# GNN edge pipeline: first-layer activations of two edge groups issued together, with SBUF buffers resized to make room

A Trainium2 kernel in Tile, reviewed for correctness before it was run.

## The reference

~~~python
import numpy as np
import jax
import jax.numpy as jnp
def _softmax(x, axis=-1):
    return jax.nn.softmax(x, axis=axis)
def _gelu(x):
    return jax.nn.gelu(x, approximate=True)
def _silu(x):
    return jax.nn.silu(x)
def _sigmoid(x):
    return jax.nn.sigmoid(x)
def _layernorm(x, axis=-1, eps=1e-05):
    m = jnp.mean(x, axis=axis, keepdims=True)
    v = jnp.var(x, axis=axis, keepdims=True)
    return (x - m) / jnp.sqrt(v + eps)
def _scatter_add(tgt, idx, src, axis=0):
    return tgt.at[idx].add(src)
def _segment_sum(src, seg, n):
    return jax.ops.segment_sum(src, seg, n)
kernel_name = 'mk_gnn_resnorm_d1_gnn_r8_42d599'
def setup_inputs(seed: int=0):
    np.random.seed(seed)
    _w = jnp.asarray
    def _rec_inputs():
        import jax
        import jax.numpy as jnp
        _gk = jax.random.key(seed)
        x = -0.000202 + 1 * jax.random.normal(jax.random.fold_in(_gk, 1), (6250, 128), jnp.float32)
        src = jax.random.randint(jax.random.fold_in(_gk, 2), (100000,), 0, 6250, jnp.int32)
        dst = jnp.minimum((6250 * jax.random.uniform(jax.random.fold_in(_gk, 3), (100000,)) ** 2.0).astype(jnp.int32), 49999)
        _o = jnp.argsort(dst, stable=True)
        src = src[_o]
        dst = dst[_o]
        return (x, src, dst)
    x, src, dst = _rec_inputs()
    def _L0_gnn_setup():
        import jax, jax.numpy as jnp
        import numpy as np
        N_NODES = 6250
        N_EDGES = 100000
        NODE_DIM = 128
        HIDDEN = 256
        def _glorot(key, shape):
            fan_in, fan_out = (shape[0], shape[1])
            lim = np.sqrt(6.0 / (fan_in + fan_out)).astype(np.float32)
            return jax.random.uniform(key, shape, jnp.float32, -lim, lim)
        key = jax.random.key(seed)
        ks = jax.random.split(key, 12)
        node_features = jax.random.normal(ks[0], (N_NODES, NODE_DIM), jnp.float32)
        edge_index = jax.random.randint(ks[1], (2, N_EDGES), 0, N_NODES, jnp.int64)
        return {'node_features': node_features, 'edge_index': edge_index, 'Wm1': _glorot(ks[2], (2 * NODE_DIM, HIDDEN)), 'bm1': jnp.zeros((HIDDEN,), jnp.float32), 'Wm2': _glorot(ks[3], (HIDDEN, HIDDEN)), 'bm2': jnp.zeros((HIDDEN,), jnp.float32), 'Wm3': _glorot(ks[4], (HIDDEN, NODE_DIM)), 'bm3': jnp.zeros((NODE_DIM,), jnp.float32), 'Wn1': _glorot(ks[5], (2 * NODE_DIM, HIDDEN)), 'bn1': jnp.zeros((HIDDEN,), jnp.float32), 'Wn2': _glorot(ks[6], (HIDDEN, NODE_DIM)), 'bn2': jnp.zeros((NODE_DIM,), jnp.float32)}
    _L0_gnn_all = _L0_gnn_setup()
    _L0_gnn_in = {k: v for k, v in _L0_gnn_all.items() if k in ('Wm1', 'bm1', 'Wm2', 'bm2', 'Wm3', 'bm3', 'Wn1', 'bn1', 'Wn2', 'bn2')}
    del _L0_gnn_all
    return {'x': x, 'src': src, 'dst': dst, 'L0_gnn_Wm1': _L0_gnn_in['Wm1'], 'L0_gnn_bm1': _L0_gnn_in['bm1'], 'L0_gnn_Wm2': _L0_gnn_in['Wm2'], 'L0_gnn_bm2': _L0_gnn_in['bm2'], 'L0_gnn_Wm3': _L0_gnn_in['Wm3'], 'L0_gnn_bm3': _L0_gnn_in['bm3'], 'L0_gnn_Wn1': _L0_gnn_in['Wn1'], 'L0_gnn_bn1': _L0_gnn_in['bn1'], 'L0_gnn_Wn2': _L0_gnn_in['Wn2'], 'L0_gnn_bn2': _L0_gnn_in['bn2']}
def reference(x, src, dst, L0_gnn_Wm1, L0_gnn_bm1, L0_gnn_Wm2, L0_gnn_bm2, L0_gnn_Wm3, L0_gnn_bm3, L0_gnn_Wn1, L0_gnn_bn1, L0_gnn_Wn2, L0_gnn_bn2):
    import jax
    import jax.numpy as jnp
    def _L0_gnn_ref(node_features, edge_index, Wm1, bm1, Wm2, bm2, Wm3, bm3, Wn1, bn1, Wn2, bn2):
        import jax, jax.numpy as jnp
        import numpy as np
        N_NODES = 6250
        N_EDGES = 100000
        NODE_DIM = 128
        HIDDEN = 256
        def _glorot(key, shape):
            fan_in, fan_out = (shape[0], shape[1])
            lim = np.sqrt(6.0 / (fan_in + fan_out)).astype(np.float32)
            return jax.random.uniform(key, shape, jnp.float32, -lim, lim)
        num_nodes = node_features.shape[0]
        row, col = (edge_index[0], edge_index[1])
        msg_in = jnp.concatenate([node_features[row], node_features[col]], axis=-1)
        h = jax.nn.relu(msg_in @ Wm1 + bm1)
        h = jax.nn.relu(h @ Wm2 + bm2)
        messages = h @ Wm3 + bm3
        agg = jax.ops.segment_sum(messages, col, num_segments=num_nodes)
        count = jax.ops.segment_sum(jnp.ones((messages.shape[0],), messages.dtype), col, num_segments=num_nodes)
        agg = agg / jnp.clip(count, 1.0)[:, None]
        node_in = jnp.concatenate([node_features, agg], axis=-1)
        upd = jax.nn.relu(node_in @ Wn1 + bn1) @ Wn2 + bn2
        return node_features + upd
    edge_index = jnp.stack([src, dst])
    x = _layernorm(x + _L0_gnn_ref(x, edge_index, L0_gnn_Wm1, L0_gnn_bm1, L0_gnn_Wm2, L0_gnn_bm2, L0_gnn_Wm3, L0_gnn_bm3, L0_gnn_Wn1, L0_gnn_bn1, L0_gnn_Wn2, L0_gnn_bn2), axis=-1)
    return x
_drawn_inputs = setup_inputs
def setup_inputs(seed=0):
    import zlib
    import numpy as np
    out = dict(_drawn_inputs(seed))
    spreads = {'L0_gnn_bm1': (0.0, 0.79),
     'L0_gnn_bm2': (0.0, 0.382),
     'L0_gnn_bm3': (0.0, 0.382),
     'L0_gnn_bn1': (0.0, 0.1),
     'L0_gnn_bn2': (0.0, 0.1)}
    factors = {}
    for name, (base, spread) in spreads.items():
        noise = np.random.default_rng([zlib.crc32(name.encode()), seed]).standard_normal(out[name].shape)
        drawn = base * np.exp(spread * noise) if base else spread * noise
        out[name] = jnp.asarray(drawn.astype(out[name].dtype))
    for name, factor in factors.items():
        out[name] = (out[name] * factor).astype(out[name].dtype)
    return out
~~~

## The kernel before

This version passed the check below.

Parts that the change does not touch are left out, as marked.

~~~python
import math
from contextlib import ExitStack
import concourse.bass as bass
import concourse.tile as tile
from concourse import mybir
from concourse.bass import ds
from concourse.masks import make_identity
from concourse._compat import with_exitstack
F32 = mybir.dt.float32
BF16 = mybir.dt.bfloat16
I32 = mybir.dt.int32
AF = mybir.ActivationFunctionType
ALU = mybir.AluOpType
AX = mybir.AxisListType
ENG = mybir.EngineType
PSUM = bass.MemoryType.PSUM
DRAM = bass.MemoryType.DRAM
P = 128
EPS = 1e-5
NONE = 16384
WN = 32
WB = 21
LATE = 6
QUADS = 42 - LATE
HALVES = 54 - LATE
PAIRS = 80 - LATE
XS = 1
B_FIRST = 4
B_EARLY = 8
B_FROM = 10
# ... lines 31 to 48 left out
):
    nc = tc.nc
    N, D = x.shape
    E = src.shape[0]
    H = wm1.shape[1]
    HC = H // P
    GT = 4
    GE = GT * P
    HE = 2 * P
    NG = -(-E // GE)
    NGF = E // GE
    LAST = E - NGF * GE
    LT = -(-LAST // P)
    NT = -(-N // P)
    NTF = N // P
    NPAD = NT * P
    NQ = 2 * WN
    R = NG // 2
    assert D == P and HC == 2 and NG == NGF + 1 and NG == 2 * R and R <= P and NG % 4 == 0
    assert E % 16 == 0 and (N - 1) + N // 16 * WB + WB < NONE
    assert LT == 2 and N < NONE and GT * WN == P and NTF % 4 == 0 and NT == NTF + 1 and B_EARLY % 4 == 0
    assert N - 1 + WB + 1 <= NPAD and 3 * WB + 1 == NQ
    assert QUADS % 2 == 0 and LATE % 2 == 0 and QUADS < HALVES < PAIRS < R - LATE and (PAIRS - QUADS) % 2 == 0
    NACC = N + WN
    LE = LATE * 2 * GE
    GL = NG - 2 * LATE
    assert (E - LE) % 16 == 0 and GL % 4 == 0
    REGIONS = ((0, QUADS, GT), (QUADS, PAIRS, 2), (PAIRS, R - LATE, 1), (R - LATE, R - 2, GT), (R - 2, R, 2))
    wide_of = [n for r0, r1, n in REGIONS for _ in range(2 * (r1 - r0))]
    unit_at, units = [], 0
    for g in range(NG):
        unit_at.append(units)
        units += GT // wide_of[g]
    const = ctx.enter_context(tc.tile_pool(name="const", bufs=1))
    dram = ctx.enter_context(tc.tile_pool(name="dram", bufs=1, space=DRAM))
    srcT = const.tile([P, NG, GT], I32, name="srcT")
    srcX = const.tile([P, 2 * XS, GT], I32, name="srcX")
    srcP = const.tile([P, 4, GT], I32, name="srcP")
    dloc = const.tile([P, NG, GT], F32, name="dloc")
    starts_i = const.tile([WN + 1, NG * GT], I32, name="starts_i")
    tilei, uniti = starts_i[0:1], starts_i[WN:WN + 1]
    morei = const.tile([1, NG], I32, name="morei")
    again_i = const.tile([1, 1], I32, name="again_i")
    RT = 2 * GT
    least = const.tile([R, RT], F32, name="least")
    ints = const.tile([R, RT + 2], I32, name="ints")
    x_sb = const.tile([P, NT, D], F32, name="x_sb")
    xT = const.tile([P, NT * P], F32, name="xT")
    acc = const.tile([P, HC + 1, NACC], F32, name="acc")
    atab = dram.tile([NT * P, H], F32, name="atab")
    btab = dram.tile([NPAD, 3, H], BF16, name="btab")
    reltab = dram.tile([2, NG, HE], BF16, name="reltab")
    dpad = dram.tile([NG * GE], I32, name="dpad")
    basetab = dram.tile([NG * GT], F32, name="basetab")
    idle = const.tile([P, HE], BF16, name="idle")
    nc.vector.memset(idle, 0.0)
    ident = const.tile([P, P], F32, name="ident")
    make_identity(nc, ident)
    iota_n = const.tile([P, 1, WN], F32, name="iota_n")
    nc.gpsimd.iota(iota_n, pattern=[[0, 1], [1, WN]], base=0, channel_multiplier=0,
                   allow_small_or_imprecise_dtypes=True)
    iota_b = const.tile([P, 1, WN], F32, name="iota_b")
    nc.vector.tensor_copy(iota_b, iota_n)
    nc.vector.memset(iota_b[:, :, WB:], 4.0 * NONE)
    row_i = const.tile([P, 1], I32, name="row_i")
    nc.gpsimd.iota(row_i, pattern=[[0, 1]], base=0, channel_multiplier=1)
    in_pairs = const.tile([R, 1], F32, name="in_pairs")
    in_quads = const.tile([R, 1], F32, name="in_quads")
    in_halves = const.tile([R, 1], F32, name="in_halves")
    late = const.tile([R, 1], F32, name="late")
    nc.vector.tensor_scalar(late, row_i[:R], float(R - LATE), None, op0=ALU.is_ge)
# ... lines 120 to 123 left out
    NB = 2 * P
    pieces = [(max(n0, WN), min(n0 + NB, N)) for n0 in range(0, N, NB)] + [(0, WN)]
    def due_row(n1):
        u = math.sqrt(n1 / N)
        return math.ceil((u + 5.5 * math.sqrt(u * (1 - u) / E)) * E / (2 * GE))
    assert due_row(WN) > LATE
    due = [min(due_row(n1), R) - LATE for _, n1 in pieces[:-1]] + [R]
    ended = const.tile([R, 1], F32, name="ended")
    nc.vector.memset(ended, 0.0)
    made = const.tile([R, 1], F32, name="made")
    nc.vector.tensor_scalar(made, row_i[:R], float(P), float(-P - WB - 1), op0=ALU.mult, op1=ALU.add)
    nc.vector.tensor_scalar(made, made, float(B_FIRST * P - WB - 1), float(N - 1), op0=ALU.max, op1=ALU.min)
    p_i = const.tile([P, 1], I32, name="p_i")
    for h in range(2):
# ... lines 138 to 140 left out
    iota_p = const.tile([P, 1], F32, name="iota_p")
    past = const.tile([P, 1], F32, name="past")
# ... lines 143 to 145 left out
    row_of = const.tile([P, 1], F32, name="row_of")
# ... lines 147 to 152 left out
    eps = const.tile([P, 1], F32, name="eps")
    nc.vector.memset(eps, EPS)
    zero = const.tile([P, 1], F32, name="zero")
    nc.vector.memset(zero, 0.0)
    def load_rows(eng, t, edges):
        row = 2 * GE
        last = (E - LE) // row
        for r0, r1, e in ((0, last // 16 * 16, LE), (last // 16 * 16, last, LE + last // 16 * 16 * row), (R - LATE, R, 0)):
# ... lines 161 to 163 left out
    w1 = const.tile([P, 2, H], F32, name="w1")
    w2 = const.tile([P, HC, H], F32, name="w2")
    w3 = const.tile([P, HC, D], F32, name="w3")
    b1 = const.tile([P, HC], F32, name="b1")
    b2 = const.tile([P, HC], F32, name="b2")
    nb2 = const.tile([P, 1, H], F32, name="nb2")
    b3 = const.tile([P, 1], F32, name="b3")
    b23 = const.tile([P, 1], F32, name="b23")
    bu1 = const.tile([P, HC], F32, name="bu1")
    wu1 = const.tile([P, 2, H], F32, name="wu1")
    wu2 = const.tile([P, HC, D], F32, name="wu2")
    bu2 = const.tile([P, 1, D], F32, name="bu2")
    x_flat = x_sb.rearrange("p t d -> p (t d)")
    NH = GT * (H + 1)
    h2s = [x_flat[:, k * NH:(k + 1) * NH].rearrange("p (j h) -> p j h", j=GT) for k in range(4)]
    SPARE = 4 * NH
    assert SPARE + 2 * 3 * H + 2 * H <= NT * P
# ... lines 181 to 187 left out
    def scratch(at, n, p=P):
        return acc_flat[:p, at:at + n]
    x_rows = [scratch(g * GE, GE).rearrange("p (j d) -> p j d", j=GT) for g in range(2 * XS)]
    x_turned = [scratch((2 * XS + k) * GE, GE) for k in range(2)]
    assert (XS + 1) * 2 * GE <= NACC
    AT = 2 * NACC
    dst_f = scratch(AT + 5 * 2 * GE, 2 * GE, R).rearrange("r (s e) -> r s e", s=2)
    BT = 2 * GE * (XS + 1)
    b_more, b_last = (scratch(BT + k * 2 * H, 2 * H).rearrange("p (t h) -> p t h", t=2) for k in range(2))
# ... lines 197 to 199 left out
    def b_term(t0, pbt, bt, rest, last):
        m = min(2, NT - t0)
        i = t0 % 4
        terms = bt[:, i:i + m]
        if not last:
            nc.scalar.copy(terms[:, :, 0], pbt[:, :m])
            nc.vector.tensor_sub(rest[:, :m], pbt[:, :m], terms[:, :, 0])
            return
        nc.scalar.copy(terms[:, :, 1], rest[:, :m])
        nc.vector.tensor_sub(terms[:, :, 2], rest[:, :m], terms[:, :, 1])
        if i + m == 4 or t0 + m == NT:
            n0 = (t0 - i) * P
# ... lines 212 to 231 left out
    ld = edge.enter_context(tc.tile_pool(name="ld", bufs=4, side="right"))
    halves = [slice(h * NQ, (h + 1) * NQ) for h in range(2)]
    def places(q):
        rb = ld.tile([P, 4, HE], BF16, name="places", bufs=2)
        for h, half in enumerate(halves):
            rows = reltab[h, 4 * q:4 * q + 4].rearrange("(o g) e -> o g e", o=1)
            nc.sync.dma_start(rb[half], rows.to_broadcast([NQ, 4, HE]))
        return rb
    with tc.tile_pool(name="prep", bufs=1) as prep, tc.tile_pool(name="pp", bufs=3, space=PSUM) as pp, tc.tile_pool(
        name="pb", bufs=5, space=PSUM
    ) as pb:
        src_i, dst_i = (scratch(AT + k * 2 * GE, 2 * GE, R).bitcast(I32) for k in range(2))
        real, src_f, rel = (scratch(AT + k * 2 * GE, 2 * GE, R) for k in (2, 3, 4))
        assert AT + 6 * 2 * GE <= 3 * NACC
        tail = (E - LE) % (2 * GE)
        HEAD = 2 * XS * GT
        src_h = prep.tile([HEAD, P], I32, name="src_h")
        src_hf = prep.tile([HEAD, P], F32, name="src_hf")
        nc.vector.memset(src_i[64:, tail:], 0)
        nc.vector.memset(dst_i[64:, tail:], NONE)
        with tc.high_priority():
            nc.scalar.dma_start(w1, wm1.rearrange("(k p) h -> p k h", p=P))
            xb = x[:NTF * P, :].rearrange("(b p i) d -> p b i d", p=P, i=4)
            for i0 in (0, 2):
                nc.sync.dma_start(x_sb[:, i0:i0 + 2, :], xb[:, 0, i0:i0 + 2])
            nc.sync.dma_start(src_h, src[LE:LE + HEAD * P].rearrange("(c p) -> c p", p=P))
            nc.vector.tensor_copy(src_hf, src_h)
            t = 4
            for n in (4, 8, 8, 8, 8, 8):
                n = min(n, NTF - t)
                nc.sync.dma_start(x_sb[:, t:t + n, :].rearrange("p (b i) d -> p b i d", i=4),
                                  xb[:, t // 4:(t + n) // 4])
# ... lines 264 to 269 left out
            nc.sync.dma_start(x_sb[:N - NTF * P, NTF, :], x[NTF * P:, :])
        with nc.allow_non_contiguous_dma(reason="a bias, one value a partition"):
            nc.scalar.dma_start(b1, bm1.rearrange("(c p) -> p c", p=P))
        nc.sync.dma_start(nb2[:, 0, :], bm2.rearrange("(o h) -> o h", o=1).to_broadcast([P, H]))
        nc.sync.dma_start(w2, wm2.rearrange("(k p) h -> p k h", p=P))
        nc.vector.memset(xT[:, N:], 0.0)
        most = prep.tile([R, RT], F32, name="most")
        span_i = prep.tile([R, RT], I32, name="span_i")
        more = prep.tile([R, 2, RT], F32, name="more")
        offs = prep.tile([R, 2, RT], F32, name="offs")
        first_of = prep.tile([R, RT], F32, name="first_of")
        worst = prep.tile([R, 2, 2], F32, name="worst")
        def by_tile(ap):
            return ap.rearrange("r (k e) -> r k e", e=P)
        def index_work():
# ... lines 285 to 288 left out
            yield
            nc.vector.tensor_reduce(most, by_tile(real), AX.X, ALU.max)
            yield
            nc.vector.tensor_tensor(most, most, least, op=ALU.max)
            nc.vector.tensor_sub(most, most, least)
            nc.vector.tensor_scalar(span_i, most, 5.0, 0.0, op0=ALU.subtract, op1=ALU.max)
            nc.vector.tensor_scalar(span_i, span_i, 4, None, op0=ALU.logical_shift_right)
            nc.vector.tensor_copy(more[:, 0], span_i)
# ... lines 297 to 308 left out
            yield
            nc.vector.tensor_tensor(by_tile(rel.bitcast(BF16)[:, :2 * GE]), by_tile(dst_i),
                                    first_of.rearrange("r (k o) -> r k o", o=1).to_broadcast([R, RT, P]),
                                    op=ALU.subtract)
            nc.sync.dma_start(reltab.rearrange("h (r s) e -> r s h e", s=2),
                              rel.bitcast(BF16)[:, :2 * GE].rearrange("r (s h e) -> r s h e", s=2, h=2))
            yield
            for s in range(2):
                nc.vector.tensor_copy(src_f[:, s * GE:(s + 1) * GE].rearrange("r (u q e) -> r u q e", u=GT, q=GT),
                                      src_i[:, s * GE:(s + 1) * GE].rearrange("r (q u e) -> r u q e", q=GT, u=GT))
            yield
            over = more[:, 1]
            nc.vector.tensor_add(over, most, quad)
            nc.vector.tensor_add(first_of, most, pair)
            nc.vector.scalar_tensor_tensor(over, over, float(WB - WN), first_of, op0=ALU.add, op1=ALU.max)
            nc.vector.tensor_scalar(over, over, float(WB - 1), None, op0=ALU.subtract)
            nc.vector.scalar_tensor_tensor(over, quad, -1.0, over, op0=ALU.mult, op1=ALU.max)
            nc.vector.scalar_tensor_tensor(over, pair, -1.0, over, op0=ALU.mult, op1=ALU.max)
            nc.vector.tensor_scalar(first_of, least, ended, -1.0, op0=ALU.subtract, op1=ALU.mult)
            nc.vector.tensor_tensor(over, over, first_of, op=ALU.max)
            nc.vector.scalar_tensor_tensor(first_of, most, 1.0 - WN, least, op0=ALU.add, op1=ALU.add)
            nc.vector.scalar_tensor_tensor(over, first_of, late, over, op0=ALU.mult, op1=ALU.max)
            nc.vector.tensor_reduce(worst, more.rearrange("r t (s j) -> r t s j", s=2), AX.X, ALU.max)
            nc.vector.tensor_scalar(worst[:, 1], worst[:, 1], 0.0, 1.0, op0=ALU.max, op1=ALU.min)
            nc.vector.tensor_copy(ints[:, :RT], least)
            nc.vector.scalar_tensor_tensor(ints[:, RT:], worst[:, 0], 1.0, worst[:, 1], op0=ALU.add, op1=ALU.mult)
# ... lines 335 to 347 left out
        BLOCKS = -(-NT // 4)
        a_rows = [scratch(NACC + k * GT * H, GT * H).rearrange("p (i h) -> p i h", i=GT) for k in range(NACC // (GT * H))]
        def heads():
            ph = pp.tile([P, HEAD], F32, name="ph", tag="pp")
# ... lines 352 to 358 left out
        def products(t0, m, k):
            pbt = pb.tile([P, 2, H], F32, name="pbt")
# ... lines 361 to 370 left out
        def turn(t0):
            m = min(4, NT - t0)
            pt = pp.tile([P, 4, P], F32, name="pt", tag="pp")
# ... lines 374 to 381 left out
        def source_columns(s):
            ps = pp.tile([P, GT, R], F32, name="ps", tag="pp")
            for j in range(GT):
                nc.tensor.transpose(ps[:, j, :], src_f[:, s * GE + j * P:s * GE + (j + 1) * P], ident[:R, :R])
            nc.vector.tensor_copy(srcT.rearrange("p (r s) j -> p s j r", s=2)[:, s], ps)
        def x_turn(g):
            px, xt = pp.tile([P, GT * P], F32, name="px", tag="pp"), x_turned[g % 2]
# ... lines 389 to 392 left out
        busy = pp.tile([P, 2, HE], F32, name="busy", tag="pp")
        for k in range(14):
            nc.tensor.matmul(busy[:, k % 2], idle[:, :P], idle, start=True, stop=True)
        turn(0)
        heads()
        for k in range(4):
            nc.tensor.matmul(busy[:, k % 2], idle[:, :P], idle, start=True, stop=True)
        work = index_work()
        early = []
        for i in range(BLOCKS):
            tiles = range(4 * i, min(4 * i + 4, NT), 2)
            rows = a_rows[i % len(a_rows)]
            for n, t0 in enumerate(tiles):
                if n == (i == 0) and i + 1 < BLOCKS:
# ... lines 407 to 428 left out
    def late_loads():
        nc.sync.dma_start(w3, wm3.rearrange("(k p) h -> p k h", p=P))
        nc.sync.dma_start(wu1, wn1.rearrange("(k p) h -> p k h", p=P))
        with nc.allow_non_contiguous_dma(reason="a bias, one value a partition"):
            nc.sync.dma_start(b2, bm2.rearrange("(c p) -> p c", p=P))
            nc.sync.dma_start(b3, bm3.rearrange("(c p) -> p c", p=P))
            nc.sync.dma_start(bu1, bn1.rearrange("(c p) -> p c", p=P))
        nc.sync.dma_start(wu2, wn2.rearrange("(k p) h -> p k h", p=P))
    with edge, tc.tile_pool(name="wk", bufs=2) as wk, tc.tile_pool(name="banks", bufs=8, space=PSUM) as banks:
        h2s.append(wk.tile([P, GT, H + 1], F32, name="h2_more", bufs=1))
        for t in h2s:
            nc.vector.memset(t[:, :, H:], 1.0)
        def bank():
            return banks.tile([P, 2, H], F32, name="bank")
        def flat_bank():
            return bank().rearrange("p t h -> p (t h)")
        def gather(idx):
            ag = ld.tile([P, GT, H], F32, name="rows")
            for j in range(GT):
                nc.gpsimd.indirect_dma_start(
                    out=ag[:, j, :], out_offset=None, in_=atab[:, :],
                    in_offset=bass.IndirectOffsetOnAxis(ap=idx[:, j:j + 1], axis=0))
            return ag
        def fetch(firsts, nk):
            bw = ld.tile([P, 2, H], BF16, name="terms", bufs=6)
            for j in range(0, len(firsts), 2 // nk):
                terms = btab[ds(firsts[j], WB + 1)].rearrange("n c h -> (n c) h")
                nc.sync.dma_start(bw[halves[j // 2], j % 2, :], terms[:NQ])
            return bw
        def hot_rows(rb):
            oht = wk.tile([P, 2, HE], BF16, name="oht")
            nc.vector.tensor_scalar(oht, rb, iota_p, None, op0=ALU.is_equal)
            return oht
        def hot_nodes(dl, ng, iota):
            oh = wk.tile([P, 2, GT, WN], F32, name="oh", bufs=6)
            nc.vector.tensor_tensor(oh[:, :ng].rearrange("p g j n -> p (g j) n"),
                                    iota.to_broadcast([P, ng * GT, WN]),
                                    dl.rearrange("p (j o) -> p j o", o=1).to_broadcast([P, ng * GT, WN]),
                                    op=ALU.is_equal)
            return oh
        quarters = [slice(q * WN, (q + 1) * WN) for q in range(GT)]
        def open_layers(ags, nts, xs=None):
            ph = [bank().rearrange("p g (c e) -> p g c e", c=HC) for _ in range(max(nts))]
            for i, nt in enumerate(nts):
                for c in range(HC):
                    if xs is not None:
                        for q in range(nt):
                            nc.tensor.matmul(ph[q][:, i, c], w1[:, 0, c * P:(c + 1) * P], xs[i][:, q * P:(q + 1) * P],
                                             start=(i == 0 and c == 0), stop=False, skip_group_check=True)
                        continue
                    for u in range(GT):
                        for q in range(nt):
                            nc.tensor.matmul(ph[q][:, i, c, u * WN:(u + 1) * WN],
                                             ags[i][quarters[q], u, c * P:(c + 1) * P],
                                             ident[quarters[q], quarters[q]], is_transpose=True,
                                             start=(i == 0 and c == 0 and u == 0), stop=False, skip_group_check=True)
            return ph
        def first_layer(ph, i, bw, oht, nt, nk):
            for c in range(HC):
                for k in range(2):
                    for h in range(nt // 2):
                        nc.tensor.matmul(ph[2 * h + k][:, i, c], bw[halves[h], k % nk, c * P:(c + 1) * P],
                                         oht[halves[h], k * P:(k + 1) * P], start=False, stop=True,
                                         skip_group_check=True)
            h1 = wk.tile([P, HC, GE], F32, name="h1", bufs=3)
            for q in range(nt):
                for c in range(HC):
                    nc.scalar.activation(h1[:, c, q * P:(q + 1) * P], ph[q][:, i, c], AF.Relu, bias=b1[:, c:c + 1])
            return h1
        def second_layer(h1, h2, nt):
            for j0 in range(0, nt, 2):
                ph2 = bank()
                for j in range(j0, j0 + 2):
                    for c in range(HC):
                        nc.tensor.matmul(ph2[:, j - j0, :], h1[:, c, j * P:(j + 1) * P],
                                         w2[:, c, :], start=(c == 0), stop=(c == HC - 1))
                nc.vector.tensor_tensor(h2[:, j0:j0 + 2, :H], ph2, nb2.to_broadcast([P, 2, H]), op=ALU.max)
                if j0 == 0:
                    add_some()
        def sums(banks):
            pgs = []
            for windows in banks:
                pg = flat_bank()
                for t in range(max(map(len, windows))):
                    for w, tiles in enumerate(windows):
                        oh, h2 = tiles[t]
                        nc.tensor.matmul(pg[w * WN:(w + 1) * WN, :H + 1], oh, h2, start=(t == 0),
                                         stop=(t == len(tiles) - 1), skip_group_check=True)
                pgs.append(pg)
            return pgs
        def part_of(pgs, nts):
            part = wk.tile([P, 2, H + 1], F32, name="part", bufs=1)
            for i, (pg, nt) in enumerate(zip(pgs, nts)):
                nc.scalar.copy(part[:nt * WN, i], pg[:nt * WN, :H + 1])
            return part
        def turned(part, nts):
            pts = [flat_bank()[:, :2 * (HC + 1) * NQ].rearrange("p (g c q) -> p g c q", g=2, q=NQ) for _ in range(2)]
            for i, nt in enumerate(nts):
                for c in range(HC + 1):
                    for h in range(nt // 2):
                        rows = (part[halves[h], i, c * P:(c + 1) * P] if c < HC
                                else part[halves[h], i, H:].to_broadcast([NQ, P]))
# ... lines 531 to 533 left out
        adds = []
        def add_up(pts, firsts, nts):
            for h in range(2):
                for i in range(len(nts)):
                    for j in range(2 * h, min(2 * h + 2, nts[i])):
                        k = j % 2 * WN
                        adds.append((acc[:, :, ds(firsts[i][j], WN)], pts[h][:, i, :, k:k + WN]))
        def add_some(n=GT):
            for window, pt in adds[:n]:
# ... lines 543 to 550 left out
        NP = NG // 2
        NTS = [LT if g == GL - 1 else GT for g in range(NG)]
        st = {}
        def nk_of(g):
            return 1 if g < 2 * HALVES or g >= GL else 2
        def make_hot(p):
            ohts[p] = hot_rows(rels[p // 2][:, 2 * (p % 2):2 * (p % 2) + 2])
            make_nodes(p)
        def make_nodes(p):
            ohs[p] = hot_nodes(dloc[:, 2 * p:2 * p + 2, :].rearrange("p g j -> p (g j)"), 2, iota_n)
        def units_of(g):
            q, n = g // 2, wide_of[g]
            tiles = [(ohs[q][:, g % 2, j, :], h2s[g % len(h2s)][:, j, :]) for j in range(NTS[g])]
            return [tiles[j:j + n] for j in range(0, NTS[g], n)]
        PIECE = -(-NACC // 8)
        clears = [acc[:, c, k * PIECE:min((k + 1) * PIECE, NACC)] for c in reversed(range(HC + 1)) for k in range(8)]
        def clear(n):
            for k in range(n):
                if k % 2:
                    nc.scalar.copy(clears[0], zero.to_broadcast(list(clears[0].shape)))
                else:
                    nc.vector.memset(clears[0], 0.0)
                clears.pop(0)
        def shape_of(k):
            n0, n1 = pieces[k]
            n = 1 if n1 == N or n1 - n0 == WN else 2
            return n1 - n0, n, (n1 - n0) // n
        def strided(ap, k):
            w, n, r = shape_of(k)
            return ap.rearrange("p (n i) -> p i n", i=n)
        def x_of(k):
# ... lines 582 to 585 left out
            part = slice((n0 - at) // 4, (n1 - at) // 4)
            if n1 - n0 == WN:
                return xT[:, at:at + 2 * NB].rearrange("p (q n) -> p q n", q=4)[:, :, part]
            return xT[:, at:at + 2 * NB].rearrange("p (j i n) -> p i j n", j=2, i=2)[:, :, :, part]
# ... lines 590 to 592 left out
        def node_stage(k, apart):
            n0, n1 = pieces[k]
            w, n, r = shape_of(k)
            xr = wk.tile([P, 2, D], F32, name="xr")
# ... lines 597 to 633 left out
            y = wk.tile([P, 2, D], F32, name="y")
            nc.vector.tensor_add(y[:r, :n], xr[:r, :n], pot[:r, :n])
            stats = wk.tile([P, 2, 6], F32, name="stats")
            mv = wk.tile([P, 2, 2], F32, name="mv")
# ... lines 638 to 640 left out
            sd = wk.tile([P, 2], F32, name="sd")
# ... lines 642 to 644 left out
            rs = wk.tile([P, 2], F32, name="rs")
            nc.vector.reciprocal(rs[:r, :n], sd[:r, :n])
            sh = wk.tile([P, 2], F32, name="sh")
            nc.vector.scalar_tensor_tensor(sh[:r, :n], mv[:r, :n, 0], -1.0, rs[:r, :n], op0=ALU.mult, op1=ALU.mult)
            for i in range(n):
                nc.scalar.activation(y[:r, i, :], y[:r, i, :], AF.Identity, bias=sh[:r, i:i + 1], scale=rs[:r, i:i + 1])
            yield
            nc.sync.dma_start(rows_of(out, k), y[:r, :n, :])
        def sources(g):
            return srcP[:, g % 4, :] if g > 4 and g % 2 else srcT[:, g, :]
        def pace(g):
            return srcP[:, g % 4, :], srcT[:, g, :]
        ohs, ohts, rels, jobs = {}, {}, {}, {}
        for r0, r1, n in REGIONS:
            m = GT if n == GT or n == 2 and r1 == PAIRS else 2
# ... lines 660 to 662 left out
        B_STEPS = B_FROM + 2 * (NT - B_EARLY) + 2
        added = {g: at + (3 if at < NG else 1) for at, gs in jobs.items() for k in gs for g in k}
        begins, step = {}, B_STEPS
        for k, r in enumerate(due):
            step = max(step, max(added[g] for g in range(min(2 * r, NG))))
            begins[step] = k
            step += 2
        assert max(begins) < NG + 7
        nodes, terms, rows = [], {}, {}
        def turn_sums(turning, at):
            if turning:
# ... lines 674 to 676 left out
                if at > NG:
                    add_some(len(adds))
        def late_weights():
            late_loads()
            none = wk.tile([16, (NG * GE - E) // 16], I32, name="none", bufs=1)
            nc.vector.memset(none, NONE)
            for to, rows in ((dpad[E - LE:GL * GE], none), (dpad[:E - LE], dst[LE:]), (dpad[GL * GE:], dst[:LE])):
                nc.sync.dma_start(to.rearrange("(p e) -> p e", p=16),
                                  rows if rows is none else rows.rearrange("(p e) -> p e", p=16))
            nc.sync.dma_start(bu2[:, 0, :], bn2.rearrange("(o h) -> o h", o=1).to_broadcast([P, D]))
        def made_weights():
            most_more = wk.tile([1, 1], F32, name="most_more", bufs=1)
            nc.vector.tensor_reduce(most_more, morei, AX.X, ALU.max)
            nc.vector.tensor_scalar(again_i, most_more, 1.0, None, op0=ALU.min)
            pb3 = bank().rearrange("p t h -> p (t h)")[:, :1]
# ... lines 692 to 695 left out
        rels[0] = first_places
        next_four, opened = [], []
        def first_step():
            opened[:] = open_layers(None, NTS[:2], [xts.pop(0), xts.pop(1)])
            ohts[0] = hot_rows(rels[0][:, :2])
            for h in range(2):
                pd = flat_bank()[:, :GT * R].rearrange("p (j r) -> p j r", j=GT)
                for j in range(GT):
                    nc.tensor.transpose(pd[:, j, :], dst_f[:, h, j * P:(j + 1) * P], ident[:R, :R])
                nc.scalar.copy(dloc.rearrange("p (r s) j -> p s j r", s=2)[:, h], pd)
            make_nodes(0)
            for t0, rest in zip(range(B_FIRST, B_EARLY, 2), (b_more, b_last)):
# ... lines 708 to 716 left out
        def node_step(k):
            if k in begins:
                nodes.append(node_stage(begins[k], begins[k] + 2 < len(pieces)))
            nodes[:] = [stage for stage in nodes if next(stage, nodes) is not nodes]
        def job_of(k, turning):
            if k in jobs:
                gs = jobs.pop(k)
                units_now = [[w for i in ks for w in units_of(i)] for ks in gs]
                nws = [len(u) for u in units_now]
                pgs = sums(units_now)
                turning = turn_sums(turning, k)
                turning = part_of(pgs, nws), [ks[0] for ks in gs], nws
            return turning
        for g in range(-4, NG + 14, 2):
            for i in range(g + 4, min(g + 6, NG)):
                terms[i] = fetch(load_bases(tilei[0:1, i * GT:(i + 1) * GT], NTS[i], ENG.SP), nk_of(i))
            if g < -2:
                continue
            if (g + 2) % 4 == 0 and g + 6 < NG:
                rels[(g + 6) // 4] = places((g + 6) // 4)
            if g < 0:
                continue
            if g >= NG:
                turning = turn_sums(turning, g)
            if g == 0:
                first_step()
            if 0 < g < NG:
                opened[:] = open_layers([rows.pop(k) for k in (g, g + 1)], NTS[g:g + 2])
            for k in (g, g + 1):
                if k < NG:
                    s = st[k] = {}
                    s["h1"] = first_layer(opened, k % 2, terms.pop(k), ohts[k // 2][:, k % 2], NTS[k], nk_of(k))
                    if k == 0:
                        next_rows()
                    if k == 2:
                        nc.scalar.copy(*pace(5))
                    if 2 * XS <= k + 2 < NG:
                        rows[k + 2] = gather(sources(k + 2))
            if g + 2 < NG:
                make_hot(g // 2 + 1)
            if g < NG:
                turning = turn_sums(turning, g)
            for k in (g, g + 1):
                if k > NG + 1:
                    turning = turn_sums(turning, k)
                if 0 <= k - 1 < NG:
                    second_layer(st.pop(k - 1)["h1"], h2s[(k - 1) % len(h2s)], NTS[k - 1])
                if k < NG:
                    node_step(k)
                else:
                    turning = job_of(k, turning)
                if k % 2 == 0 and 2 <= k and k + 5 < NG:
                    nc.vector.tensor_copy(*pace(k + 5))
                if k >= NG:
                    node_step(k)
            if g < NG:
                turning = job_of(g, turning)
            if g < 6:
                clear(8)
            if g == 0:
                more_rows()
            t0 = B_EARLY + (g - B_FROM) // 2
# ... lines 779 to 788 left out
            if g == NG + 2:
                with tc.high_priority():
                    again = nc.values_load(
                        again_i[0:1, 0:1], min_val=0, max_val=1,
                        skip_runtime_bounds_check_because="0 or 1, by its computation")
        assert not st and not adds and not jobs and not turning and not clears and not xts and not terms and not rows
        assert not nodes
        turns.close()
        order.close()
        dpad_row = dpad.rearrange("(o e) -> o e", o=1)
        with tc.If(again > 0, preferred_fallthrough_block=True, label="again"):
            with tc.For_i(0, NG, 1) as g:
# ... lines 801 to 803 left out
                dcol = wk.tile([P, GT], I32, name="dcol", bufs=1)
                bcol = wk.tile([P, GT], F32, name="bcol", bufs=1)
                dl = wk.tile([P, GT], F32, name="dl", bufs=1)
                db = wk.tile([P, HE], I32, name="db", bufs=1)
                with nc.allow_non_contiguous_dma(reason="a destination a partition"):
                    nc.sync.dma_start(dcol, dpad[ds(g * GE, GE)].rearrange("(j p) -> p j", p=P))
                for h, half in enumerate(halves):
                    nc.sync.dma_start(db[half], dpad_row[:, ds(g * GE + h * HE, HE)].to_broadcast([NQ, HE]))
                nc.sync.dma_start(bcol, basetab.rearrange("(o t) -> o t", o=1)[:, ds(g * GT, GT)].to_broadcast([P, GT]))
                nc.vector.tensor_sub(dl, dcol, bcol)
                with tc.For_i(0, more, 1):
                    idx = wk.tile([P, GT], I32, name="idx")
                    nc.vector.tensor_copy(idx, srcT[:, ds(g, 1), :].rearrange("p o j -> p (o j)"))
                    pbc = wk.tile([P, 2], F32, name="pbc")
                    for h, half in enumerate(halves):
                        nc.vector.tensor_scalar(pbc[half], bcol[half, 2 * h:2 * h + 2], iota_p[half], None, op0=ALU.add)
                    ti = wk.tile([1, GT], I32, name="ti")
                    nc.vector.tensor_scalar_min(ti, tilei[0:1, ds(g * GT, GT)], float(N - 1))
                    ag, bw = gather(idx), fetch(load_bases(ti, GT, ENG.SP), 2)
                    oht = wk.tile([P, 2, HE], BF16, name="oht")
                    for k in range(2):
                        nc.vector.tensor_scalar(oht[:, 0, k * P:(k + 1) * P], db[:, k * P:(k + 1) * P], pbc[:, k:k + 1],
                                                None, op0=ALU.is_equal)
                    oh = hot_nodes(dl, 1, iota_b)
                    h1 = first_layer(open_layers([ag], [GT]), 0, bw, oht[:, 0], GT, 2)
                    second_layer(h1, h2s[0], GT)
                    part = part_of(sums([[[(oh[:, 0, j, :], h2s[0][:, j, :])] for j in range(GT)]]), [GT])
                    add_up(turned(part, [GT]), [load_bases(ti, GT, ENG.DVE)], [GT])
                    add_some()
                    for t, by in ((tilei[0:1, ds(g * GT, GT)], float(WB)), (bcol, float(WB)), (dl, -float(WB))):
                        nc.vector.tensor_scalar(t, t, by, None, op0=ALU.add)
            for k in range(len(pieces)):
                for _ in node_stage(k, False):
                    pass
_INS = ['x', 'src', 'dst', 'L0_gnn_Wm1', 'L0_gnn_bm1', 'L0_gnn_Wm2', 'L0_gnn_bm2', 'L0_gnn_Wm3',
        'L0_gnn_bm3', 'L0_gnn_Wn1', 'L0_gnn_bn1', 'L0_gnn_Wn2', 'L0_gnn_bn2']
_OUTS = [((6250, 128), 'float32')]
def kernel(**inputs):
    import numpy as _np
    import concourse.bacc as _bacc
# ... lines 844 to 848 left out
    for name in _INS:
        a = _np.ascontiguousarray(inputs[name])
        arrays[f"in_{name}_dram"] = a
        args.append(nc.dram_tensor(f"in_{name}_dram", a.shape, _mybir.dt.from_np(a.dtype), kind="ExternalInput").ap())
    for i, (shape, dtype) in enumerate(_OUTS):
        dt = _mybir.dt.from_np(_np.dtype(dtype))
        args.append(nc.dram_tensor(f"out_{i}_dram", shape, dt, kind="ExternalOutput").ap())
    with _tile.TileContext(nc) as tc:
        kernel_body(tc, *args)
    r = _run(nc, [arrays], core_ids=[0])
    got = tuple(r.results[0][f"out_{i}_dram"] for i in range(len(_OUTS)))
    return got[0]
~~~

## The change

The first-layer ReLUs of two neighbouring edge groups are merged. Each ScalarE instruction now covers the same tile and feature chunk of both groups in one PSUM bank, which halves the count of fixed per-instruction costs. `first_layer` keeps only the matmuls, and a new `first_relus` evacuates the pair into one larger `h1` tile with a view per group. The space comes from a bf16 `dloc`, one `oh` buffer fewer, and `idle` moving into the short-lived preparation pool.

~~~diff
--- before.py
+++ after.py
@@ -83,9 +83,9 @@
     dram = ctx.enter_context(tc.tile_pool(name="dram", bufs=1, space=DRAM))
     srcT = const.tile([P, NG, GT], I32, name="srcT")
     srcX = const.tile([P, 2 * XS, GT], I32, name="srcX")
     srcP = const.tile([P, 4, GT], I32, name="srcP")
-    dloc = const.tile([P, NG, GT], F32, name="dloc")
+    dloc = const.tile([P, NG, GT], BF16, name="dloc")
     starts_i = const.tile([WN + 1, NG * GT], I32, name="starts_i")
     tilei, uniti = starts_i[0:1], starts_i[WN:WN + 1]
     morei = const.tile([1, NG], I32, name="morei")
     again_i = const.tile([1, 1], I32, name="again_i")
@@ -99,10 +99,8 @@
     btab = dram.tile([NPAD, 3, H], BF16, name="btab")
     reltab = dram.tile([2, NG, HE], BF16, name="reltab")
     dpad = dram.tile([NG * GE], I32, name="dpad")
     basetab = dram.tile([NG * GT], F32, name="basetab")
-    idle = const.tile([P, HE], BF16, name="idle")
-    nc.vector.memset(idle, 0.0)
     ident = const.tile([P, P], F32, name="ident")
     make_identity(nc, ident)
     iota_n = const.tile([P, 1, WN], F32, name="iota_n")
     nc.gpsimd.iota(iota_n, pattern=[[0, 1], [1, WN]], base=0, channel_multiplier=0,
@@ -244,8 +242,10 @@
         real, src_f, rel = (scratch(AT + k * 2 * GE, 2 * GE, R) for k in (2, 3, 4))
         assert AT + 6 * 2 * GE <= 3 * NACC
         tail = (E - LE) % (2 * GE)
         HEAD = 2 * XS * GT
+        idle = prep.tile([P, HE], BF16, name="idle")
+        nc.vector.memset(idle, 0.0)
         src_h = prep.tile([HEAD, P], I32, name="src_h")
         src_hf = prep.tile([HEAD, P], F32, name="src_hf")
         nc.vector.memset(src_i[64:, tail:], 0)
         nc.vector.memset(dst_i[64:, tail:], NONE)
@@ -459,9 +459,9 @@
             oht = wk.tile([P, 2, HE], BF16, name="oht")
             nc.vector.tensor_scalar(oht, rb, iota_p, None, op0=ALU.is_equal)
             return oht
         def hot_nodes(dl, ng, iota):
-            oh = wk.tile([P, 2, GT, WN], F32, name="oh", bufs=6)
+            oh = wk.tile([P, 2, GT, WN], F32, name="oh", bufs=5)
             nc.vector.tensor_tensor(oh[:, :ng].rearrange("p g j n -> p (g j) n"),
                                     iota.to_broadcast([P, ng * GT, WN]),
                                     dl.rearrange("p (j o) -> p j o", o=1).to_broadcast([P, ng * GT, WN]),
                                     op=ALU.is_equal)
@@ -489,13 +489,17 @@
                     for h in range(nt // 2):
                         nc.tensor.matmul(ph[2 * h + k][:, i, c], bw[halves[h], k % nk, c * P:(c + 1) * P],
                                          oht[halves[h], k * P:(k + 1) * P], start=False, stop=True,
                                          skip_group_check=True)
-            h1 = wk.tile([P, HC, GE], F32, name="h1", bufs=3)
-            for q in range(nt):
+        def first_relus(ph, nts):
+            n = len(nts)
+            h1 = wk.tile([P, HC, 2, GE], F32, name="h1")
+            for q in range(max(nts)):
                 for c in range(HC):
-                    nc.scalar.activation(h1[:, c, q * P:(q + 1) * P], ph[q][:, i, c], AF.Relu, bias=b1[:, c:c + 1])
-            return h1
+                    m = sum(q < nt for nt in nts)
+                    nc.scalar.activation(h1[:, c, :m, q * P:(q + 1) * P], ph[q][:, :m, c], AF.Relu,
+                                         bias=b1[:, c:c + 1])
+            return [h1[:, :, i] for i in range(n)]
         def second_layer(h1, h2, nt):
             for j0 in range(0, nt, 2):
                 ph2 = bank()
                 for j in range(j0, j0 + 2):
@@ -743,25 +747,26 @@
             if 0 < g < NG:
                 opened[:] = open_layers([rows.pop(k) for k in (g, g + 1)], NTS[g:g + 2])
             for k in (g, g + 1):
                 if k < NG:
-                    s = st[k] = {}
-                    s["h1"] = first_layer(opened, k % 2, terms.pop(k), ohts[k // 2][:, k % 2], NTS[k], nk_of(k))
+                    first_layer(opened, k % 2, terms.pop(k), ohts[k // 2][:, k % 2], NTS[k], nk_of(k))
                     if k == 0:
                         next_rows()
                     if k == 2:
                         nc.scalar.copy(*pace(5))
                     if 2 * XS <= k + 2 < NG:
                         rows[k + 2] = gather(sources(k + 2))
+            if g < NG:
+                st[g], st[g + 1] = first_relus(opened, NTS[g:g + 2])
             if g + 2 < NG:
                 make_hot(g // 2 + 1)
             if g < NG:
                 turning = turn_sums(turning, g)
             for k in (g, g + 1):
                 if k > NG + 1:
                     turning = turn_sums(turning, k)
                 if 0 <= k - 1 < NG:
-                    second_layer(st.pop(k - 1)["h1"], h2s[(k - 1) % len(h2s)], NTS[k - 1])
+                    second_layer(st.pop(k - 1), h2s[(k - 1) % len(h2s)], NTS[k - 1])
                 if k < NG:
                     node_step(k)
                 else:
                     turning = job_of(k, turning)
@@ -824,9 +829,11 @@
                     for k in range(2):
                         nc.vector.tensor_scalar(oht[:, 0, k * P:(k + 1) * P], db[:, k * P:(k + 1) * P], pbc[:, k:k + 1],
                                                 None, op0=ALU.is_equal)
                     oh = hot_nodes(dl, 1, iota_b)
-                    h1 = first_layer(open_layers([ag], [GT]), 0, bw, oht[:, 0], GT, 2)
+                    ph = open_layers([ag], [GT])
+                    first_layer(ph, 0, bw, oht[:, 0], GT, 2)
+                    h1, = first_relus(ph, [GT])
                     second_layer(h1, h2s[0], GT)
                     part = part_of(sums([[[(oh[:, 0, j, :], h2s[0][:, j, :])] for j in range(GT)]]), [GT])
                     add_up(turned(part, [GT]), [load_bases(ti, GT, ENG.DVE)], [GT])
                     add_some()
~~~

## The check

The check is the build for the chip, then a run in the instruction-level simulator with its race detector on. The run must end, and the outputs must be finite and agree with the reference within bounds. The ways it can end:

A. it passes
B. a data race: two accesses to the same memory (SBUF, PSUM or DRAM) that nothing orders, a PSUM bank conflict among them
C. a semaphore race: a wait that different increments can meet, or an increment or clear that is not ordered with a wait and can change what the wait sees
D. deadlock or hang: instructions wait on each other for ever, whether the build finds the cycle, the simulator stops, or the run times out
E. NaN or inf turns up in an output or on the way
F. wrong values: finite, but they differ from the reference by more than the check allows
G. a read of memory that was never written or still holds another tile's data, or an access out of bounds
H. the build refuses the kernel: no space, an operand or instruction that the hardware rules do not allow, or a check of the builder such as low-precision accumulation
I. the chip stops the program with an error

## The review, before the run

**SBUF space (least trusted).** `h1` grows from 3 × 4096 B per partition to 2 × 8192 B, so it needs 4096 B more.
- The savings are 1568 B from `dloc` (196·4·2), 1024 B from one `oh` slot and 512 B from `idle`, 3104 B in total. The edge phase therefore needs 992 B more than before.
- The visible constants come to about 145.5 KB after the change, of which `acc` is 75.4 KB and `x_sb` and `xT` are 25.1 KB each. `ld` takes 26.6 KB and the visible `wk` tiles about 35.7 KB.
- The Trainium skill's SBUF page gives about 208 KiB usable, 212,992 B. That leaves roughly 5 KB for any `node_stage` tiles in the lines that are not shown, where the old version left about 6 KB.
- It cannot be closed from the visible code. Three separate small savings look like shaving until it fits, but a refusal for space is the main risk.

**Slots of `h1`.** `first_relus` at trip g allocates the tile for (g, g+1). In the same trip, `second_layer(st.pop(k - 1), ...)` reads group g-1 from the previous tile and group g from this one. The third tile comes at g+2, after the last reader of pair (g-2, g-1). Two slots are enough, and the wait points only to earlier work. Group NG-1 is popped at k = NG, so `assert not st` holds.

**Slots of `oh`, 6 to 5.** Each tile serves one pair. Five `h2s` buffers force the job for groups 4q..4q+3 to run by the end of trip 4q+4. By then `make_hot(g // 2 + 1)` has made pair 2q+3, so pairs 2q..2q+3 are live: four tiles. Five slots do not deadlock.

**PSUM.** `ph` is still one bank per tile q, with both groups inside. All matmuls of a pair now precede its reads. The old order read group 0 between the two groups' matmuls to the same bank. Banks are still allocated in the same order (`open_layers`, `turned`, `second_layer`, `sums`), and `ph` is still live until the second group's last ReLU. `start` flags are unchanged. Tile orders PE against ACT.

**Short group.** `NTS` is 2 only at g = GL - 1 = 183, the odd member of its pair, so nts = [4, 2]. `m = sum(q < nt for nt in nts)` gives 2, 2, 1, 1, and `:m` selects group 0 for q = 2 and 3. That avoids the unwritten half of banks 2 and 3. Unwritten `h1[:, :, 1, 256:]` is never read, because `second_layer` stops at nt = 2. A pair [2, 4] would break this, but none occurs.

**Shapes.** Output `h1[:, c, :m, q*P:(q+1)*P]` and input `ph[q][:, :m, c]` are both [128, m, 128]. The returned view `h1[:, :, i]` is [P, HC, GE], as `second_layer` expects. The `again` path uses nts = [GT], m = 1, and unpacks one view.

**bf16 `dloc`.** It is compared with `iota_n`, 0..31. Integers to 256 are exact in bf16, and larger offsets, padding near 16384 included, stay far outside 0..31 after rounding. `oh` stays F32. Mixed F32 and BF16 tensor inputs already occur in `nc.vector.tensor_sub(rest[:, :m], pbt[:, :m], terms[:, :, 0])`. The `again` loop builds its own F32 `dl` from `dcol` and `bcol`. The ScalarE write goes to SBUF, so the PSUM narrow-write rule does not apply.

**`idle`.** It is memset before the warm-up matmuls into `busy`, which lie inside the `prep` block. No later use is visible. Tile orders reuse of its bytes by `wk`.

**Gather pacing.** `nc.scalar.copy(*pace(5))` now precedes the pair's ReLUs in code order. `gather(sources(5))` still follows it and depends on its data. `terms` keeps six live tiles in six slots and `rows` two in four.

**Numerics.** Each element still gets the same ReLU and bias.

A 84%, B 2%, C 0.5%, D 2%, E 0.5%, F 2%, G 1.5%, H 7%, I 0.5%

Forecast: A

## The result

The version passed the check. It also gave the right result on a Trainium2 chip.

## An earlier try

An earlier version of this change read memory that it had not written, or went out of bounds:

~~~text
RuntimeError: Attempt to read data for psum tensor bank_20280 (id: 1058) accessed memory that's potentially conflicting with
  - bank_20214 (line 442, id: 1051)
~~~

From that version to this one:

~~~diff
--- before.py
+++ after.py
@@ -489,20 +489,20 @@
                     for h in range(nt // 2):
                         nc.tensor.matmul(ph[2 * h + k][:, i, c], bw[halves[h], k % nk, c * P:(c + 1) * P],
                                          oht[halves[h], k * P:(k + 1) * P], start=False, stop=True,
                                          skip_group_check=True)
         def first_relus(ph, nts):
             n = len(nts)
             h1 = wk.tile([P, HC, 2, GE], F32, name="h1")
             for q in range(max(nts)):
                 for c in range(HC):
-                    g0 = sum(q >= nt for nt in nts)
-                    nc.scalar.activation(h1[:, c, g0:n, q * P:(q + 1) * P], ph[q][:, g0:n, c], AF.Relu,
+                    m = sum(q < nt for nt in nts)
+                    nc.scalar.activation(h1[:, c, :m, q * P:(q + 1) * P], ph[q][:, :m, c], AF.Relu,
                                          bias=b1[:, c:c + 1])
             return [h1[:, :, i] for i in range(n)]
         def second_layer(h1, h2, nt):
             for j0 in range(0, nt, 2):
                 ph2 = bank()
                 for j in range(j0, j0 + 2):
                     for c in range(HC):
                         nc.tensor.matmul(ph2[:, j - j0, :], h1[:, c, j * P:(j + 1) * P],
                                          w2[:, c, :], start=(c == 0), stop=(c == HC - 1))
~~~

## Which parts matter

Each of these was run through the same check:

- the change without its part at lines 103 to 248 (from `idle = const.tile([P, HE], BF16, name="idle")`) of the kernel before: passed the check
- the change without its part at lines 463 to 463 (from `oh = wk.tile([P, 2, GT, WN], F32, name="oh", bufs=6)`) of the kernel before: passed the check

## Why

**Which group a merged ReLU may read.** This place decides the change, and the earlier try shows it. `NG` is 196, `GL` is 184 and `LT` is 2, so `NTS` is 2 only for group 183. The only uneven pair is (182, 183), with nts = [4, 2].

For that pair `open_layers` opens four banks, because it takes `max(nts)`. Group 183 writes only the first two: its inner loops run over `range(nt)`, and `first_layer` runs `for h in range(nt // 2)`. The group-1 halves of `ph[2]` and `ph[3]` are never written.

The passing line is `m = sum(q < nt for nt in nts)`. It gives 2, 2, 1, 1, and `:m` keeps group 0 for q = 2 and 3. The earlier line `g0 = sum(q >= nt for nt in nts)` gave 0, 0, 1, 1. Its slice `g0:n` then kept group 1 and dropped group 0, which is backwards twice:
- it read PSUM halves that the new tile had not written, where bytes of an earlier bank tile remained;
- it left tiles 2 and 3 of group 182 unwritten in `h1`, although `second_layer` reads all four.

The tool stopped at the first, "accessed memory that's potentially conflicting with". For nts = [4, 4] and for [GT] both forms select the same groups, so only this one pair tells the versions apart. The passing form is a prefix, so it needs the short group second. A pair [2, 4] would select wrongly (not run).

**PSUM accumulation.** In each bank only the first write of group 0 sets `start`. The other writes have `start=False`. They overwrite where the written-bit is clear and add where it is set, as the Trainium skill's page "PSUM — Partial Sum Buffer" states. The change alters no flag. `first_relus` comes after both calls of `first_layer`, so each bank is complete before ScalarE reads it. Tile derives that order from the reads and writes of `ph`.

**`h1` with two slots.** The tile of one trip is written before `second_layer(st.pop(k - 1), ...)` reads the last group of the previous tile, so two tiles are live. The next tile is first written a trip later, after that reader in code order. One slot would place the waiting ReLU before the holder's last reader in code order (not run).

**`oh` with five slots, and space.** The version passed with five slots, so five suffice. It also passed with six, and separately with `idle` still in `const`. `oh` costs 2·4·32·4 = 1024 B per slot and `idle` 512 B per partition. At least 1024 B was therefore spare, and neither part was needed alone for the check. Leaving out both together, or returning `dloc` to F32, was not run.

**bf16 `dloc`.** `hot_nodes` compares it with 0..31, and bf16 holds integers to 256 exactly. A larger offset is still outside 0..31 after rounding, so no false match arises. Offsets that had to be told apart above 256 would have broken here. The `again` loop builds its own F32 `dl`.

**Not settled.** Nothing shown says whether the check's inputs made `again` equal to 1, so the edited body of that loop may only have been built. No timing is shown, so the gain is unproved.

## On a chip

A simulator pass leaves real engine timing open. The check does look for a PSUM bank touched by two engines at once, which the Trainium skill's page on PSUM says the hardware neither arbitrates nor stalls. For this version the result above reports a right answer on a Trainium2 chip, which is evidence for those inputs only and does not rule out every timing.

## The review in hindsight

The forecast was right. The deciding step was under "Short group": it counted 2, 2, 1, 1 for nts = [4, 2] and concluded "That avoids the unwritten half of banks 2 and 3." The earlier try failed at that very slice. The remark that a pair [2, 4] would break it is also sound.

The doubt about space was fair on the visible code, but it was not borne out. SBUF space was named the least trusted place, with the reasoning "Three separate small savings look like shaving until it fits". The runs with a part left out show that the `oh` saving and the `idle` saving were each unnecessary on their own, so at least 1024 B was free. The printed code could not show this, because some lines are omitted, and the review said so. The group slice, chosen afresh for each tile and right for only one order of an uneven pair, is where the earlier try failed, and the review settled it by counting.

## What to carry to other kernels

When two groups are merged into one instruction, work out the slice for the pair of unequal length and list which halves were written and which the consumer will read. Equal pairs hide a reversed slice, since both forms then select everything. A prefix chosen by a count is right only if the short member comes last, so check where it falls. Several small space savings in one change do not prove that each was needed: two of them here could be left out singly.
